# A change to a kernel

A Trainium2 kernel in raw Bass. Each change is traced through the code before it is run; then its result is given, and at the end why.

## The inputs

From the reference program:

~~~python
kernel_name = 'mk_cond_resid_d4_seqx_r4_1d0675'
~~~

The reference program's inputs, by name, type and shape:

~~~text
x: float32 [32, 256, 256]
cond_512: float32 [32, 128]
L0_cond_down_project: float32 [256, 64]
L0_cond_down_gamma: float32 [128, 64]
L0_cond_down_beta: float32 [128, 64]
L0_cond_up_project: float32 [64, 256]
L0_cond_up_gamma: float32 [128, 256]
L0_cond_up_beta: float32 [128, 256]
L1_cond_weight: float32 [256, 256]
L1_cond_bias: float32 [256]
L1_cond_affine_w: float32 [256, 128]
L1_cond_affine_b: float32 [256]
L2_cond_k_aff_w: float32 [256, 128]
L2_cond_k_aff_b: float32 [256]
L2_cond_k_w: float32 [256, 256]
L2_cond_k_b: float32 [256]
L2_cond_o_aff_w: float32 [256, 128]
L2_cond_o_aff_b: float32 [256]
L2_cond_o_w: float32 [256, 256]
L2_cond_o_b: float32 [256]
L3_cond_W_dec: float32 [128, 7710]
L3_cond_b_dec: float32 [7710]
L3_cond_V: float32 [30, 256]
~~~

## The kernel

This version passes the check below. Parts that the changes do not touch are left out, as marked.

~~~python
from contextlib import ExitStack
import numpy as np
import concourse.bass as bass
from concourse import mybir
F32 = mybir.dt.float32
ALU = mybir.AluOpType
ACT = mybir.ActivationFunctionType
AX = mybir.AxisListType
P = 128
C = 2
H, DH = 16, 16
G = 8
NG = 32
NQ = 4
NC = 4
CLAMP = 256.0
EPS = 1e-8
SETUP = 11392
UNROLL = 6
PA_STYLE1, PA_STYLEK, PA_DEMOD1, PA_N = 0, 2, 4, 6
PB_STYLEO, PB_DEMODO, PB_ULAST, PB_U = 0, 2, 4, 5
def build(nc, xT, condT, from_cond, w3T, columns, dproj, uproj, kb, wdec, bdec, bdec_last, vmat, ident, outT):
    B, _, _, S = xT.shape
    D = C * P
    HID = uproj.shape[0]
    K = vmat.shape[0]
    CD = condT.shape[0]
    GAIN = float(np.float32(1.0) / np.sqrt(CD).astype(np.float32))
    SCALE = 1.0 / float(np.sqrt(DH))
    KP = HID // 2 + 2
    PB_N = PB_U + C * K
    NROW = 2 * HID + 2 * D + D
    R_DG, R_DB, R_UG, R_UB, R_DK = 0, HID, 2 * HID, 2 * HID + D, 2 * HID + 2 * D
    W = C * S
    assert W == 512 and S == 2 * P and D == H * DH
    with ExitStack() as ctx:
        def sb(name, shape, dt=F32):
            return ctx.enter_context(nc.sbuf_tensor(name, shape, dt))
        def psum(name):
            return ctx.enter_context(nc.psum_tensor(name, [P, W], F32))
        def sem(name):
            return ctx.enter_context(nc.semaphore(name))
        rows_dram = nc.dram_tensor("rows_dram", [B, NROW], F32).ap()
        v_dram = nc.dram_tensor("v_dram", [2, P, W], F32).ap()
# ... lines 45 to 50 left out
        afb, b1s, obs = cols[:, 0:3], cols[:, 3], cols[:, 4]
        bds, bdl = sb("bds", [P, C, K]), sb("bdl", [P, 1])
        vms = sb("vms", [P, D])
# ... lines 54 to 56 left out
        pa, pb = sb("pa", [P, PA_N]), sb("pb", [P, 2, PB_N])
        wd, wu = sb("wd", [P, C, HID]), sb("wu", [HID, D])
        w1, wk, wo = sb("w1", [P, C, D]), sb("wk", [P, 2, C, D]), sb("wo", [P, 2, C, D])
# ... lines 60 to 62 left out
        x2 = sb("x2", [P, UNROLL, W])
        kx = sb("kx", [P, W])
# ... lines 65 to 71 left out
        sc, ex, pr, on, ot, zz, xo0 = (su[:, (D + 1) * K + W * n:(D + 1) * K + W * (n + 1)] for n in range(7))
        xo = [xo0, su[:, 0:W]]
        x3 = sb("x3", [P, 2, W])
        rr = sb("rr", [P, S])
# ... lines 76 to 84 left out
        def setup_columns(at, n):
            return su[:, at:at + n * C * B].rearrange("p (n c b) -> p n c b", n=n, c=C)
# ... lines 87 to 91 left out
        ps_h, ps_f, ps_1, ps_k = (psum(n) for n in ("ps_h", "ps_f", "ps_1", "ps_k"))
        ps_o = ps_k
        ps_g = ctx.enter_context(nc.psum_tensor("ps_g", [P, 4, W], F32))
        ps_s, ps_t, ps_a, ps_l = (ps_g[:, n, :] for n in range(4))
        LOW, LOWP = slice(HID, HID + K), slice(HID, HID + KP)
# ... lines 97 to 102 left out
        out_st = [sem("out_st0"), sem("out_st1")]
# ... lines 104 to 107 left out
        pa_ready, pb_ready, w1_ready, wo_ready = sem("pa_ready"), sem("pb_ready"), sem("w1_ready"), sem("wo_ready")
# ... lines 109 to 111 left out
        down_done, up_done, l1_done, key_done = sem("down_done"), sem("up_done"), sem("l1_done"), sem("key_done")
        hid_ready, x1_ready, y1_ready, yc_ready, x2_ready = (
            sem("hid_ready"), sem("x1_ready"), sem("y1_ready"), sem("yc_ready"), sem("x2_ready"))
        kx_ready, ct_ready, km_ready, vt_ready = sem("kx_ready"), sem("ct_ready"), sem("km_ready"), sem("vt_ready")
        s_done, max_ready, sd_ready, ex_ready = sem("s_done"), sem("max_ready"), sem("sd_ready"), sem("ex_ready")
        sum_ready, inv_ready, pr_ready = sem("sum_ready"), sem("inv_ready"), sem("pr_ready")
        pt_ready, am_ready = sem("pt_ready"), sem("am_ready")
        av_done, on_ready, t_done, ot_ready = sem("av_done"), sem("on_ready"), sem("t_done"), sem("ot_ready")
        o_done, z_ready, x3_ready = sem("o_done"), sem("z_ready"), sem("x3_ready")
        r_done, rr_ready, l3_done, xo_ready = sem("r_done"), sem("rr_ready"), sem("l3_done"), sem("xo_ready")
        def after(eng, s, b, per=1):
            if isinstance(b, int) and b < 0:
                return
            eng.wait_ge(s, (b + 1) * per if per > 1 else b + 1)
        def pair_count(b, par):
            return (b - par) * 8 + 16
        def quarters_count(b, slot):
            return (b - slot) * (8 * NQ) + 16 * NQ
        N_SMALL = 7
# ... lines 131 to 133 left out
        FIRST, LAST = 8, 26
        assert (LAST - FIRST) % UNROLL == 0 and LAST + 5 < B
        def has(b):
            return not isinstance(b, int) or 0 <= b < B
        def steps(eng, step):
            for i in range(-4, FIRST):
                step(i, i % UNROLL)
            with eng.Fori(FIRST, LAST - UNROLL + 1, UNROLL) as i:
                for j in range(UNROLL):
                    step(i + j, (FIRST + j) % UNROLL)
            for i in range(LAST, B + 2):
                step(i, i % UNROLL)
        block = ctx.enter_context(nc.Block())
        @block.sync
        def _(sp):
            sp.dma_start(cond[:, :], condT).then_inc(ld_cond, 16)
            sp.dma_start(fcs[:, 0:3 * D], from_cond[:, 0:3 * D]).then_inc(ld_cond, 16)
            sp.dma_start(cols[:, :, :], columns).then_inc(ld_cond, 16)
            sp.dma_start(w3s[:, :, :, :], w3T).then_inc(ld_w3, 16)
            small = [(dpj[:, :, :], dproj), (upj[:, :], uproj), (kbr[:, :], kb.to_broadcast([P, D])),
                     (bds[:, :, :], bdec), (bdl[LOW, :], bdec_last), (vms[LOW, :], vmat), (idn[:, :], ident)]
            assert len(small) == N_SMALL
            sp.wait_ge(zero_m, 1)
            for dst, src in small:
                sp.dma_start(dst, src).then_inc(ld_small, 16)
            sp.dma_start(xin[:, 0, :], xT[0].rearrange("p c s -> p (c s)")).then_inc(x_in[0], 16)
            sp.dma_start(xin[:, 1, :], xT[1].rearrange("p c s -> p (c s)")).then_inc(x_in[1], 16)
            sp.wait_ge(su_act, SA_ROWS)
            sp.dma_start(rows_dram[:, 0:R_DK], rows[:, 0:R_DK]).then_inc(rows_out, 16)
            sp.wait_ge(su_dve, SU_ROWS)
            sp.dma_start(rows_dram[:, R_DK:], rows[:, R_DK:]).then_inc(rows_out, 16)
            sp.wait_ge(rows_out, 32)
            def load(b, par):
                after(sp, x1_ready, b - 2)
                sp.dma_start(xin[:, par, :], xT[b].rearrange("p c s -> p (c s)")).then_inc(x_in[par], 16)
                if b >= 4:
                    after(sp, wk_ready, b - 2)
                after(sp, wd_ready, b - 2)
                after(sp, wu_ready, b - 2)
                sp.dma_start(bc[:, par, :], rows_dram[b:b + 1, :].to_broadcast([P, NROW])).then_inc(bc_in[par], 16)
            load(2, 0)
            load(3, 1)
            def keys_to_diagonal(b, slot):
                after(sp, ct_ready, b)
                after(sp, s_done, b - 2)
                for q in range(2):
                    for a in range(2):
                        part = slice(64 * q + a, 64 * q + 64, 2)
                        sp.dma_start(bk[part, slot, 2 * q + a, :], ct[part, :]).then_inc(bk_in[slot], 16)
            def values_out(b, slot):
                after(sp, vt_ready, b)
                if b >= 2:
                    sp.wait_ge(bv_in[slot], quarters_count(b - 2, slot))
                sp.dma_start(v_dram[slot], vt[:, slot, :]).then_inc(v_out[slot], 16)
            def values_to_diagonal(b, slot):
                sp.wait_ge(v_out[slot], pair_count(b, slot))
                after(sp, av_done, b - 2)
                by_quadrant = v_dram[slot].rearrange("(q r) (c f) -> c r q f", q=NQ, c=NC)
                for c in range(NC):
                    sp.dma_start(bv[32 * c:32 * c + 32, slot, c, :].rearrange("r (q f) -> r q f", q=NQ), by_quadrant[c]).then_inc(bv_in[slot], 16)
            sp.wait_ge(zero_k, 1)
            sp.wait_ge(zero_v, 1)
            keys_to_diagonal(0, 0)
            values_out(0, 0)
            for b in range(1, B):
                if b + 3 < B:
                    load(b + 3, (b + 1) % 2)
                keys_to_diagonal(b, b % 2)
                values_to_diagonal(b - 1, (b - 1) % 2)
                values_out(b, b % 2)
            values_to_diagonal(B - 1, (B - 1) % 2)
        @block.tensor
        def _(pe):
            pe.wait_ge(ld_cond, 16 * 3)
            for n in range(3):
                for c in range(C):
                    mm = pe.matmul(ps_h[:, (n * C + c) * B:(n * C + c + 1) * B], afs[n][:, c * P:(c + 1) * P],
                                   cond[:, :], start=True, stop=True, skip_group_check=True)
            mm.then_inc(su_pe, 1)
            first, second = (cond[:, b:b + 1].to_broadcast([CD, P]) for b in range(2))
            pe.wait_ge(ld_gamma, 16)
            pe.matmul(ps_f[:, 0:2 * HID], first, gbd, start=True, stop=True)
            pe.matmul(ps_1[:, :], first, gbu, start=True, stop=True).then_inc(su_pe, 1)
            pe.wait_ge(su_act, SA_SQK)
            pe.wait_ge(su_dve, SU_STY2)
            for c in range(C):
                mm = pe.matmul(ps_g[0:B, 0, 0:D], sty2[:, 1, c, :], x3[:, 0, c * D:(c + 1) * D],
                               start=(c == 0), stop=(c == C - 1))
            mm.then_inc(su_pe, 1)
            pe.matmul(ps_g[0:B, 1, 0:2 * HID], cond[:, :], gbd, start=True, stop=True)
            pe.matmul(ps_g[0:B, 2, :], cond[:, :], gbu, start=True, stop=True).then_inc(su_pe, 1)
            pe.wait_ge(su_act, SA_SQ)
            pe.wait_ge(ld_small, 16 * N_SMALL)
            def second_scales():
                pe.wait_ge(su_act, SA_ROWS)
                pe.matmul(ps_g[:, 2, 0:2 * HID], second, gbd, start=True, stop=True)
                pe.matmul(ps_l, second, gbu, start=True, stop=True).then_inc(su_pe, 1)
            def first_key_demodulations():
                pe.wait_ge(su_dve, SU_ROWS)
                for b in range(2):
                    mm = pe.matmul(ps_g[:, 0, b * D:(b + 1) * D], idn[0:B, b:b + 1].to_broadcast([B, P]), rows[:, R_DK:R_DK + D],
                                   start=True, stop=True)
                mm.then_inc(su_pe, 1)
            def variances(out, n, sq):
                for o in range(C):
                    for c in range(C):
                        mm = pe.matmul(out[:, o * B:(o + 1) * B], sq[:, c * D + o * P:c * D + (o + 1) * P], sty2[:, n, c, :],
                                       start=(c == 0), stop=(c == C - 1), skip_group_check=True)
                mm.then_inc(su_pe, 1)
            def decoder(c):
                pe.wait_ge(ld_wdec[c], 16 * 4)
                after(pe, dec_turned, c - 1)
                of_half = wds[:, c * P * K:(c + 1) * P * K].rearrange("p (q h n) -> p q h n", q=4, h=2)
                for h in range(2):
                    for q in range(4):
                        mm = pe.matmul(ps_g[32 * q:32 * q + 32, 2 + h, 0:16 * K], cond[:, :],
                                       of_half[:, q, h, :], start=True, stop=True, skip_group_check=True)
                mm.then_inc(dec_done, 1)
            def decoder_last():
                pe.matmul(ps_h[LOW, 0:B], wds[:, D * K:(D + 1) * K], cond[:, :], start=True, stop=True,
                          skip_group_check=True).then_inc(su_pe, 1)
            def last_row(b):
                return min(b, B - 1) if isinstance(b, int) else b
            def down_and_l3_in(b, par, b3, slot):
                if has(b):
                    after(pe, wd_ready, b)
                    pe.wait_ge(x_in[par], pair_count(b, par))
                    after(pe, hid_ready, b - 1)
                if has(b3):
                    after(pe, pb_ready, b3)
                    after(pe, x3_ready, b3)
                    after(pe, rr_ready, b3 - 1)
                for c in range(C):
                    if has(b):
                        for n in range(HID // 32):
                            mm = pe.matmul(ps_h[32 * n:32 * n + 32, 0:S], wd[:, c, 32 * n:32 * n + 32], xin[:, par, c * S:(c + 1) * S],
                                           start=(c == 0), stop=(c == C - 1), skip_group_check=True)
                        if c == C - 1:
                            mm.then_inc(down_done, 1)
                    if has(b3):
                        mm = pe.matmul(ps_h[LOW, 0:S], pb[:, slot, PB_U + c * K:PB_U + (c + 1) * K], x3[:, slot, c * S:(c + 1) * S],
                                       start=(c == 0), stop=(c == C - 1), skip_group_check=True)
                        if c == C - 1:
                            mm.then_inc(r_done, 1)
            def up_and_l3_out(b, b3):
                if has(b):
                    after(pe, wu_ready, b)
                    after(pe, hid_ready, b)
                    after(pe, x1_ready, b - 1)
                if has(b3):
                    after(pe, rr_ready, b3)
                    after(pe, xo_ready, b3 - 1)
                for c in range(C):
                    if has(b):
                        mm = pe.matmul(ps_f[:, c * S:(c + 1) * S], wu[:, c * P:(c + 1) * P], hid[:, :],
                                       start=True, stop=True, skip_group_check=True)
                        if c == C - 1:
                            mm.then_inc(up_done, 1)
                    if has(b3):
                        mm = pe.matmul(ps_l[:, c * S:(c + 1) * S], vms[LOWP, c * P:(c + 1) * P], rr[LOWP, :],
                                       start=True, stop=True, skip_group_check=True)
                        if c == C - 1:
                            mm.then_inc(l3_done, 1)
            def l1(b):
                after(pe, w1_ready, b)
                after(pe, x1_ready, b)
                after(pe, y1_ready, b - 1)
                for o in range(C):
                    for c in range(C):
                        mm = pe.matmul(ps_1[:, o * S:(o + 1) * S], w1[:, c, o * P:(o + 1) * P],
                                       x1[:, c * S:(c + 1) * S], start=(c == 0), stop=(c == C - 1),
                                       skip_group_check=True)
                mm.then_inc(l1_done, 1)
            def key(b, slot, par):
                after(pe, wk_ready, b)
# ... lines 309 to 311 left out
                for a in range(2):
                    for c in range(C):
                        mm = pe.matmul(ps_k[:, a * D:(a + 1) * D], x2[:, slot, c * S + a * P:c * S + (a + 1) * P],
                                       wk[:, par, c, :], start=(c == 0), stop=(c == C - 1), skip_group_check=True)
                mm.then_inc(key_done, 1)
            def scores(b, slot):
                after(pe, km_ready, b)
                pe.wait_ge(bk_in[slot], quarters_count(b, slot))
                after(pe, sd_ready, b - 1)
                for m in range(NG // NC):
                    for c in range(NC):
                        g = c * (NG // NC) + m
                        mm = pe.matmul(ps_s[32 * c:32 * c + 32, m * NQ * H:(m + 1) * NQ * H], km[:, 2 * H * g:2 * H * (g + 1)],
                                       bk[:, slot, :, H * g:H * g + H], start=True, stop=True, skip_group_check=True)
                mm.then_inc(s_done, 1)
            def attend(b, slot):
                pe.wait_ge(bv_in[slot], quarters_count(b, slot))
                after(pe, am_ready, b)
                after(pe, on_ready, b - 1)
                after(pe, dec_turned, min(b, 1))
                for m in range(NG // NQ):
                    for q in range(NQ):
                        g, v = m * NQ + q, q * (NG // NQ) + m
                        mm = pe.matmul(ps_a[32 * q:32 * q + 32, m * NC * DH:(m + 1) * NC * DH], am[:, 2 * H * g:2 * H * (g + 1)],
                                       bv[:, slot, :, DH * v:DH * v + DH], start=True, stop=True, skip_group_check=True)
                mm.then_inc(av_done, 1)
            def turn(b):
                after(pe, on_ready, b)
                after(pe, ot_ready, b - 1)
                for c in range(C):
                    for a in range(2):
                        mm = pe.transpose(ps_t[:, c * S + a * P:c * S + (a + 1) * P], on[:, a * D + c * P:a * D + (c + 1) * P], idn[:, :])
                mm.then_inc(t_done, 1)
            def out_proj(b, par):
                after(pe, wo_ready, b)
                after(pe, ot_ready, b)
                after(pe, z_ready, b - 1)
                after(pe, kx_ready, last_row(b + 3))
                for o in range(C):
                    for c in range(C):
                        mm = pe.matmul(ps_o[:, o * S:(o + 1) * S], wo[:, par, c, o * P:(o + 1) * P],
                                       ot[:, c * S:(c + 1) * S], start=(c == 0), stop=(c == C - 1),
                                       skip_group_check=True)
                mm.then_inc(o_done, 1)
            def fill(i, j):
                down_and_l3_in(i + 4, j % 2, i - 2, j % 2)
                if i == -4:
                    variances(ps_k, 0, x2[:, 0, :])
                if i == -2:
                    decoder(0)
                if has(i + 1):
                    scores(i + 1, (j + 1) % 2)
                up_and_l3_out(i + 4, i - 2)
                if has(i + 3):
                    key(i + 3, (j + 3) % UNROLL, (j + 1) % 2)
                if i == -4:
                    second_scales()
                l1(i + 4)
                if i == -4:
                    first_key_demodulations()
                    pe.wait_ge(bc1_ready, 2)
                    variances(ps_t, 2, x2[:, 1, :])
            def step(i, j):
                if i == B:
                    out_proj(i - 1, (j + 1) % 2)
                if i == 2:
                    pe.wait_ge(su_dve, SU_LAST)
                if has(i + 4) or has(i - 2):
                    down_and_l3_in(i + 4, j % 2, i - 2, j % 2)
                if has(i + 1):
                    scores(i + 1, (j + 1) % 2)
                if i == B - 1:
                    attend(i, j % 2)
                if has(i - 1) and i < B:
                    out_proj(i - 1, (j + 1) % 2)
                if has(i) and i < B - 1:
                    attend(i, j % 2)
                if has(i + 4) or has(i - 2):
                    up_and_l3_out(i + 4, i - 2)
                if has(i + 3):
                    key(i + 3, (j + 3) % UNROLL, (j + 1) % 2)
                if has(i):
                    turn(i)
                if has(i + 4):
                    l1(i + 4)
                if i == 0:
                    after(pe, on_ready, 0)
                    decoder(1)
                    decoder_last()
            for i in range(-4, 0):
                fill(i, i % UNROLL)
            for i in range(0, B + 2):
                step(i, i % UNROLL)
        @block.scalar
        def _(act):
            def load_decoder(c):
                ends = [c * P * K + n * 32 * K for n in range(4)] + [P * K if c == 0 else (D + 1) * K]
                for at, end in zip(ends, ends[1:]):
                    act.dma_start(wds[:, at:end], wdec[:, at:end]).then_inc(ld_wdec[c], 16)
            act.dma_start(fcs[:, 3 * D:], from_cond[:, 3 * D:]).then_inc(ld_gamma, 16)
            act.wait_ge(ld_w3, 16)
            act.activation(x3[:, 0, :], wks[:, :, :].rearrange("p c d -> p (c d)"), ACT.Square).then_inc(su_act, 1)
            act.activation(x2[:, 0, :], w1s[:, :, :].rearrange("p c d -> p (c d)"), ACT.Square)
            act.activation(x2[:, 1, :], wos[:, :, :].rearrange("p c d -> p (c d)"), ACT.Square).then_inc(su_act, 1)
            load_decoder(0)
            act.wait_ge(su_pe, SP_BC0)
            act.copy(bc[:, 0, 0:2 * HID], ps_f[:, 0:2 * HID])
            act.copy(bc[:, 0, R_UG:R_UG + 2 * D], ps_1[:, :]).then_inc(bc0_ready, 1)
            act.wait_ge(su_dve, SU_VARK)
            act.activation(rk1[:, :], rk0[:, :], ACT.Sqrt).then_inc(su_act, 1)
            act.wait_ge(su_pe, SP_ROWS)
            act.copy(rows[:, 0:2 * HID], ps_g[0:B, 1, 0:2 * HID])
            act.copy(rows[:, R_UG:R_UG + 2 * D], ps_g[0:B, 2, :]).then_inc(su_act, 1)
            def put_styles():
                act.wait_ge(su_dve, SU_STY)
                act.copy(pa_all[:, :, PA_STYLE1:PA_STYLE1 + 2].rearrange("p b c -> p c b"), sty[:, 0, :, :])
                act.copy(pa_all[:, :, PA_STYLEK:PA_STYLEK + 2].rearrange("p b c -> p c b"), sty[:, 1, :, :])
                act.copy(pb_all[:, :, PB_STYLEO:PB_STYLEO + 2].rearrange("p b c -> p c b"), sty[:, 2, :, :]).then_inc(su_act, 1)
                act.wait_ge(su_act, SA_STY)
                act.copy(pa[:, 0:PA_DEMOD1], pa_all[:, 0, 0:PA_DEMOD1]).then_inc(su_act, 1)
            def put_demodulation():
                act.wait_ge(su_dve, SU_DEMOD1)
                act.copy(pa[:, PA_DEMOD1:], pa_all[:, 0, PA_DEMOD1:]).then_inc(pa_ready, 1)
            def root(n, su):
                act.wait_ge(su_dve, su)
                act.activation(dt1[:, n, :, :], dem[:, n, :, :], ACT.Sqrt).then_inc(su_act, 1)
            def store(b, par):
                after(act, xo_ready, b)
                act.dma_start(outT[bass.ds(b, 1), :, :, :].rearrange("o p c s -> p (o c s)"), xo[par]).then_inc(out_st[par], 16)
            def mask_keys(b):
                if isinstance(b, int) and b == 0:
                    act.wait_ge(su_dve, SU_PAIR)
                after(act, ct_ready, b)
                after(act, s_done, b - 1)
                for x in range(2):
                    ins = act.activation(km[:, :].rearrange("p (u x h) -> p x u h", x=2, h=H)[:, x], ct[:, :].rearrange("p (u h) -> p u h", h=H), ACT.Copy, scale=odd[:, x:x + 1])
                ins.then_inc(km_ready, 1)
# ... lines 449 to 462 left out
            def first_wo():
                act.wait_ge(su_act, SA_STY)
                act.copy(pb[:, 0, 0:PB_DEMODO], pb_all[:, 0, 0:PB_DEMODO]).then_inc(pb0_ready, 1)
                act.wait_ge(pb0_ready, 1)
                scale_wo(0)
            def first_demodulation():
                act.wait_ge(su_dve, SU_DEMODO)
                act.copy(pb[:, 0, PB_DEMODO:PB_ULAST], pb_all[:, 0, PB_DEMODO:PB_ULAST]).then_inc(pb0_ready, 1)
                act.wait_ge(pb0_ready, 2)
            def first_decoder():
                act.wait_ge(dec_out, 2)
                act.wait_ge(su_dve, SU_LAST)
                act.copy(pb[:, 0, PB_ULAST:], pb_all[:, 0, PB_ULAST:]).then_inc(pb_ready, 1)
            def make_wo(b, par):
                after(act, r_done, b - 2)
                after(act, rr_ready, b - 2)
                act.copy(pb[:, par, :], pb_all[:, bass.ds(b, 1), :].rearrange("p o n -> p (o n)")).then_inc(pb_ready, 1)
                after(act, pb_ready, b)
                after(act, o_done, b - 2)
                scale_wo(par)
            def scale_wo(par):
                for c in range(C):
                    ins = act.activation(wo[:, par, c, :], wos[:, c, :], ACT.Copy, scale=pb[:, par, PB_STYLEO + c:PB_STYLEO + c + 1])
                ins.then_inc(wo_ready, 1)
            def relu(b):
                after(act, down_done, b)
                after(act, up_done, b - 1)
                act.activation(hid[:, :], ps_h[0:HID, 0:S], ACT.Relu).then_inc(hid_ready, 1)
            def y(b):
                after(act, l1_done, b)
                after(act, pa_ready, b)
                after(act, yc_ready, b - 1)
                for c in range(C):
                    ins = act.activation(y1[:, c * S:(c + 1) * S], ps_1[:, c * S:(c + 1) * S], ACT.Identity,
                                         scale=pa[:, PA_DEMOD1 + c:PA_DEMOD1 + c + 1], bias=b1s[:, c:c + 1])
                ins.then_inc(y1_ready, 1)
            def mask_probs(b):
                after(act, pt_ready, b)
                after(act, av_done, b - 1)
                for x in range(2):
                    ins = act.activation(am[:, :].rearrange("p (u x h) -> p x u h", x=2, h=H)[:, x], pt[:, :].rearrange("p (u h) -> p u h", h=H), ACT.Copy, scale=pair[:, x:x + 1])
                ins.then_inc(am_ready, 1)
            def exp(b):
                after(act, sd_ready, b)
                after(act, pr_ready, b - 1)
                after(act, sum_ready, b - 1)
                act.activation(ex, sc, ACT.Exp, scale=SCALE).then_inc(ex_ready, 1)
            def take_turned(b):
                after(act, t_done, b)
                after(act, o_done, b - 1)
                act.copy(ot, ps_t).then_inc(ot_ready, 1)
            def z(b, par):
                after(act, o_done, b)
                after(act, x3_ready, b - 1)
                for c in range(C):
                    ins = act.activation(zz[:, c * S:(c + 1) * S], ps_o[:, c * S:(c + 1) * S], ACT.Identity,
                                         scale=pb[:, par, PB_DEMODO + c:PB_DEMODO + c + 1], bias=obs[:, c:c + 1])
                ins.then_inc(z_ready, 1)
            def r(b, par):
                after(act, r_done, b)
                after(act, l3_done, b - 1)
                if isinstance(b, int) and b == 0:
                    act.wait_ge(zero_m, 3)
                act.activation(rr[LOW, :], ps_h[LOW, 0:S], ACT.Identity, bias=pb[LOW, par, PB_ULAST:PB_ULAST + 1]).then_inc(rr_ready, 1)
            def fill(i, j):
                relu(i + 4)
                if i == -4:
                    put_styles()
                put_parameters(i + 4)
                make_w1(i + 4)
                if i == -3:
                    root(1, SU_VARO)
                if i == -4:
                    load_decoder(1)
                    root(0, SU_VAR1)
                    act.wait_ge(su_pe, SP_BC1)
                    act.copy(bc[:, 1, 0:2 * HID], ps_g[:, 2, 0:2 * HID]).then_inc(bc1_ready, 1)
                    act.copy(bc[:, 1, R_UG:R_UG + 2 * D], ps_l).then_inc(bc1_ready, 1)
                    put_demodulation()
                if has(i + 1):
                    exp(i + 1)
                    mask_keys(i + 2)
                y(i + 4)
                if i == -3:
                    mask_keys(0)
                if i == -1:
                    mask_probs(0)
            def step(i, j):
                if isinstance(i, int) and i < 0:
                    fill(i, j)
                    return
                if isinstance(i, int) and i == B:
                    z(i - 1, (j + 1) % 2)
                if has(i + 4):
                    put_parameters(i + 4)
                if has(i + 4):
                    relu(i + 4)
                if has(i - 2):
                    r(i - 2, j % 2)
                if has(i + 4):
                    make_w1(i + 4)
                if has(i + 1):
                    exp(i + 1)
                if isinstance(i, int) and i == 1:
                    first_demodulation()
                if has(i - 1) and not (isinstance(i, int) and i == B):
                    z(i - 1, (j + 1) % 2)
                if has(i + 2):
                    mask_keys(i + 2)
                if isinstance(i, int) and i == 0:
                    first_wo()
                if isinstance(i, int) and i == 1:
                    first_decoder()
                if has(i) and not (isinstance(i, int) and i == 0):
                    make_wo(i, j % 2)
                if has(i):
                    take_turned(i)
                if has(i + 1):
                    mask_probs(i + 1)
                if has(i - 2):
                    store(i - 2, j % 2)
                if has(i + 4):
                    y(i + 4)
            steps(act, step)
            for par in range(2):
                act.wait_ge(out_st[par], 16 * B // 2)
        @block.gpsimd
        def _(pool):
            pool.memset(vms[:, :], 0.0).then_inc(zero_m, 1)
            pool.memset(pb_all[:, :, PB_ULAST:PB_N], 0.0).then_inc(zero_m, 1)
            pool.memset(rr[:, :], 0.0).then_inc(zero_m, 1)
            pool.memset(bk[:, :, :, :], 0.0).then_inc(zero_k, 1)
            def make_x2(b, slot):
                after(pool, yc_ready, b)
                after(pool, x1_ready, b)
                after(pool, x3_ready, b - UNROLL)
                after(pool, key_done, b - UNROLL)
                pool.tensor_tensor(x2[:, slot, :], x1[:, :], yc[:, :], ALU.add).then_inc(x2_ready, 1)
            def decoder_bias(c):
                pool.wait_ge(dec_turned, c + 1)
                pool.wait_ge(ld_small, 16 * N_SMALL)
                dst = pb_all[:, :, PB_U + c * K:PB_U + (c + 1) * K]
                pool.tensor_tensor(dst, dst, bds[:, c, :].unsqueeze(1).to_broadcast([P, B, K]), ALU.add).then_inc(dec_out, 1)
            def probs(b):
                after(pool, inv_ready, b)
                after(pool, ex_ready, b)
                after(pool, pt_ready, b - 1)
                pool.tensor_tensor(pr.rearrange("p (u j) -> p u j", j=H), ex.rearrange("p (u j) -> p u j", j=H),
                                   sinv[:, :].unsqueeze(2).to_broadcast([P, NG, H]), ALU.mult).then_inc(pr_ready, 1)
            def make_x3(b, slot, par):
                after(pool, z_ready, b)
                after(pool, x2_ready, b)
                after(pool, xo_ready, b - 2)
                pool.tensor_tensor(x3[:, par, :], x2[:, slot, :], zz, ALU.add).then_inc(x3_ready, 1)
            def make_wk(b, par):
                after(pool, pa_ready, b)
# ... lines 619 to 621 left out
                pool.tensor_tensor(wk[:, par, :, :], wks[:, :, :], bc[:, par, R_DK:R_DK + D].unsqueeze(1).to_broadcast([P, C, D]),
                                   ALU.mult).then_inc(wk_half, 1)
                after(pool, wk_half, b - 4)
                pool.tensor_tensor(wk[:, par, :, :], wk[:, par, :, :], pa[:, PA_STYLEK:PA_STYLEK + C].unsqueeze(2).to_broadcast([P, C, D]),
# ... lines 626 to 639 left out
            def scale_up(b, par):
                row = bc[:, par, :]
                if isinstance(b, int) and b == 1:
                    pool.wait_ge(bc1_ready, 2)
                after(pool, up_done, b - 1)
                pool.tensor_tensor(wu[:, :], upj[:, :], row[0:HID, R_UG:R_UG + D], ALU.mult).then_inc(wu_half, 1)
                after(pool, wu_half, b)
                pool.tensor_tensor(wu[:, :], wu[:, :], row[0:HID, R_UB:R_UB + D], ALU.add).then_inc(wu_ready, 1)
            def fill(i, j):
                scale_down(i + 5, (j + 1) % 2)
                scale_up(i + 5, (j + 1) % 2)
                if has(i + 1):
                    probs(i + 1)
                make_x2(i + 4, (j + 4) % UNROLL)
                if i == -1:
                    decoder_bias(0)
            def step(i, j):
                if isinstance(i, int) and i < 0:
                    fill(i, j)
                    return
                if has(i + 4):
                    make_wk(i + 4, j % 2)
                if has(i + 3) and not (isinstance(i, int) and i == 0):
                    make_x2(i + 3, (j + 3) % UNROLL)
                if isinstance(i, int) and i == 1:
                    decoder_bias(1)
                if has(i + 5):
                    scale_down(i + 5, (j + 1) % 2)
                if has(i + 1):
                    probs(i + 1)
                if has(i - 1):
                    make_x3(i - 1, (j - 1) % UNROLL, (j + 1) % 2)
                if has(i + 5):
                    scale_up(i + 5, (j + 1) % 2)
            pool.wait_ge(ld_small, 16 * N_SMALL)
            pool.wait_ge(bc0_ready, 1)
            scale_down(0, 0)
            scale_up(0, 0)
            pool.memset(bv[:, :, :, :], 0.0).then_inc(zero_v, 1)
            steps(pool, step)
        @block.vector
        def _(dve):
            count = [0]
            def setup(ins):
                count[0] += 1
                ins.then_inc(su_dve, 1)
                dve.wait_ge(su_dve, count[0])
            dve.wait_ge(su_pe, SP_STY)
            dve.wait_ge(ld_cond, 16 * 3)
            styles = ps_h[:, 0:3 * C * B].rearrange("p (n c b) -> p n c b", n=3, c=C)
# ... lines 690 to 698 left out
            def newton(var, root, tmp, out):
                yield dve.reciprocal(tmp, root)
                yield dve.tensor_tensor(root, tmp, tmp, ALU.mult)
                yield dve.scalar_tensor_tensor(out=root, in0=root, scalar=-0.5, in1=var, op0=ALU.mult, op1=ALU.mult)
                yield dve.scalar_tensor_tensor(out=out, in0=root, scalar=1.5, in1=tmp, op0=ALU.add, op1=ALU.mult)
# ... lines 704 to 710 left out
            def variances(n, ps, made):
                dve.wait_ge(su_pe, made)
                setup(dve.tensor_scalar(dem[:, n, :, :].rearrange("p c b -> p (c b)"), ps[:, 0:C * B], EPS, None, ALU.add))
# ... lines 714 to 724 left out
            def output_variances():
                variances(1, ps_t, SP_VARO)
                assert count[0] == SU_VARO
            def output_demodulation():
                demodulation(1, SA_ROOTO, pb_all[:, :, PB_DEMODO:PB_DEMODO + 2])
                assert count[0] == SU_DEMODO
# ... lines 731 to 736 left out
            def decoder_last():
                dve.wait_ge(zero_m, 2)
                dve.wait_ge(ld_small, 16 * N_SMALL)
                dve.wait_ge(su_pe, SP_LAST)
                setup(dve.tensor_scalar(pb_all[LOW, :, PB_ULAST], ps_h[LOW, 0:B], bdl[LOW, 0:1], None, ALU.add))
                assert count[0] == SU_LAST
# ... lines 743 to 767 left out
            def clip(b):
                after(dve, y1_ready, b)
                after(dve, x2_ready, b - 1)
                dve.tensor_scalar(yc[:, :], y1[:, :], -CLAMP, CLAMP, ALU.max, ALU.min).then_inc(yc_ready, 1)
# ... lines 772 to 777 left out
            def turn_keys(b, slot):
                after(dve, kx_ready, b)
                after(dve, km_ready, b - 1)
                if not isinstance(b, int) or b >= 1:
                    dve.wait_ge(bk_in[1 - slot], quarters_count(b - 1, 1 - slot))
                dve.transpose(ct[:, :].rearrange("p (u h) -> p h u", h=H),
                              kx[:, :].rearrange("p (a h d) -> p h d a", a=2, h=H)).then_inc(ct_ready, 1)
            def turn_values(b, slot):
                after(dve, kx_ready, b)
                if not isinstance(b, int) or b >= 2:
                    dve.wait_ge(v_out[slot], pair_count(b - 2, slot))
                dve.transpose(vt[:, slot, :].rearrange("p (u d) -> p d u", d=DH),
                              kx[:, :].rearrange("p (a j d) -> p d j a", a=2, j=H)).then_inc(vt_ready, 1)
            def softmax_max(b):
                after(dve, s_done, b)
                dve.tensor_reduce(smax[:, :], ps_s.rearrange("p (u j) -> p u j", j=H), AX.X, ALU.max).then_inc(max_ready, 1)
            def softmax_shift(b):
                after(dve, max_ready, b)
                after(dve, ex_ready, b - 1)
                dve.tensor_tensor(sc.rearrange("p (u j) -> p u j", j=H), ps_s.rearrange("p (u j) -> p u j", j=H),
                                  smax[:, :].unsqueeze(2).to_broadcast([P, NG, H]), ALU.subtract).then_inc(sd_ready, 1)
            def softmax_sum(b):
                after(dve, ex_ready, b)
                dve.tensor_reduce(ssum[:, :], ex.rearrange("p (u j) -> p u j", j=H), AX.X, ALU.add).then_inc(sum_ready, 1)
            def softmax_inverse(b):
                after(dve, sum_ready, b)
                after(dve, pr_ready, b - 1)
                dve.reciprocal(sinv[:, :], ssum[:, :]).then_inc(inv_ready, 1)
            def turn_probs(b):
                after(dve, pr_ready, b)
                after(dve, am_ready, b - 1)
                dve.transpose(pt[:, :].rearrange("p (v e) -> p v e", e=2 * H),
                              pr.rearrange("p (v a j) -> p v j a", a=2, j=H)).then_inc(pt_ready, 1)
            def turn_attended(b):
                after(dve, av_done, b)
                after(dve, t_done, b - 1)
                dve.transpose(on.rearrange("p (r h d) -> p d r h", r=2, h=H),
                              ps_a.rearrange("p (m c d) -> p d c m", c=NC, d=DH)).then_inc(on_ready, 1)
            def make_out(b, par):
                after(dve, l3_done, b)
                after(dve, x3_ready, b)
                if not isinstance(b, int) or b >= 2:
                    dve.wait_ge(out_st[par], (b - par) * 8)
                dve.tensor_tensor(xo[par], x3[:, par, :], ps_l, ALU.add).then_inc(xo_ready, 1)
            def fill(i, j):
                if i == -2:
                    turn_decoder(0)
                if has(i + 1):
                    softmax_max(i + 1)
                    softmax_shift(i + 1)
                make_x1(i + 4, j % 2)
                if i == -4:
                    first_demodulation()
                if has(i + 1):
                    softmax_sum(i + 1)
                    softmax_inverse(i + 1)
                make_wk(i + 4, j % 2)
                if has(i + 1):
                    turn_probs(i + 1)
                if has(i + 3):
                    take_keys(i + 3)
                if i == -1:
                    clip(i + 4)
                if has(i + 3):
                    turn_keys(i + 3, (j + 1) % 2)
                if i == -3:
                    output_demodulation()
                if i < -1:
                    clip(i + 4)
                if i == -4:
                    rows_of_pairs()
                    output_variances()
                if has(i + 3):
                    turn_values(i + 3, (j + 1) % 2)
            def step(i, j):
                if isinstance(i, int) and i < 0:
                    fill(i, j)
                    return
                if has(i + 3) and not (isinstance(i, int) and i == 0):
                    clip(i + 3)
                if isinstance(i, int) and i == 1:
                    turn_decoder(1)
                    decoder_last()
                if has(i + 1):
                    softmax_max(i + 1)
                    softmax_shift(i + 1)
                if has(i + 1):
                    softmax_sum(i + 1)
                    softmax_inverse(i + 1)
                if has(i):
                    turn_attended(i)
                if has(i + 4):
                    make_x1(i + 4, j % 2)
                if has(i - 2):
                    make_out(i - 2, j % 2)
                if has(i + 1):
                    turn_probs(i + 1)
                if has(i + 3):
                    take_keys(i + 3)
                    turn_keys(i + 3, (j + 1) % 2)
                    turn_values(i + 3, (j + 1) % 2)
            steps(dve, step)
def kernel(x, cond_512, L0_cond_down_project, L0_cond_down_gamma, L0_cond_down_beta, L0_cond_up_project,
           L0_cond_up_gamma, L0_cond_up_beta, L1_cond_weight, L1_cond_bias, L1_cond_affine_w, L1_cond_affine_b,
           L2_cond_k_aff_w, L2_cond_k_aff_b, L2_cond_k_w, L2_cond_k_b, L2_cond_o_aff_w, L2_cond_o_aff_b,
           L2_cond_o_w, L2_cond_o_b, L3_cond_W_dec, L3_cond_b_dec, L3_cond_V):
    import numpy as _np
    import concourse.bacc as _bacc
    from concourse import mybir as _mybir
    from concourse.bass_utils import run_bass_kernel_spmd as _run
    B, S, D = x.shape
    K = L3_cond_V.shape[0]
    def chunks(w):
        w = _np.asarray(w)
        return w.reshape(D // 128, 128, -1).transpose(1, 0, 2)
    def column(v):
        return _np.asarray(v).reshape(D // 128, 128).T
    arrays = {
        "xT": _np.asarray(x).transpose(0, 2, 1).reshape(B, D // 128, 128, S).transpose(0, 2, 1, 3),
        "condT": _np.asarray(cond_512).T,
        "from_cond": _np.concatenate([_np.asarray(L1_cond_affine_w).T, _np.asarray(L2_cond_k_aff_w).T,
                                      _np.asarray(L2_cond_o_aff_w).T, _np.asarray(L0_cond_down_gamma),
                                      _np.asarray(L0_cond_down_beta), _np.asarray(L0_cond_up_gamma),
                                      _np.asarray(L0_cond_up_beta)], 1),
        "w3T": _np.stack([chunks(_np.asarray(w).T) for w in (L1_cond_weight, L2_cond_k_w, L2_cond_o_w)], 1),
        "columns": _np.stack([column(v) for v in (L1_cond_affine_b, L2_cond_k_aff_b, L2_cond_o_aff_b,
                                                  L1_cond_bias, L2_cond_o_b)], 1),
        "dproj": chunks(L0_cond_down_project),
        "uproj": _np.asarray(L0_cond_up_project),
        "kb": _np.asarray(L2_cond_k_b).reshape(1, D),
        "wdec": _np.asarray(L3_cond_W_dec),
        "bdec": chunks(_np.asarray(L3_cond_b_dec)[:D * K].reshape(D, K)),
        "bdec_last": _np.asarray(L3_cond_b_dec)[D * K:].reshape(K, 1),
        "vmat": _np.asarray(L3_cond_V),
        "ident": _np.eye(128, dtype=_np.float32),
    }
    arrays = {n: _np.ascontiguousarray(a) for n, a in arrays.items()}
    nc = _bacc.Bacc("TRN2", target_bir_lowering=False, num_devices=1)
    args = [nc.dram_tensor(n, a.shape, _mybir.dt.from_np(a.dtype), kind="ExternalInput").ap() for n, a in arrays.items()]
    args.append(nc.dram_tensor("outT", arrays["xT"].shape, _mybir.dt.float32, kind="ExternalOutput").ap())
    build(nc, *args)
    r = _run(nc, [arrays], core_ids=[0])
    out = _np.asarray(r.results[0]["outT"])
    return out.transpose(0, 2, 1, 3).reshape(B, D, S).transpose(0, 2, 1)
~~~

## The check

Each version is built for the chip and then run in the instruction-level simulator with its race detector on. The run must end, and the outputs must be finite and agree with the reference within bounds. A version can fail by a data race, a semaphore race, a deadlock, NaN or inf, wrong values, a read of memory that it has not written, or a refusal by the build. The simulator fills memory that was never written with NaN and refuses most reads of bytes that still belong to an earlier tile.

## Change 1, to the kernel above

~~~diff
--- before.py
+++ after.py
@@ -118,6 +118,8 @@
         pt_ready, am_ready = sem("pt_ready"), sem("am_ready")
         av_done, on_ready, t_done, ot_ready = sem("av_done"), sem("on_ready"), sem("t_done"), sem("ot_ready")
         o_done, z_ready, x3_ready = sem("o_done"), sem("z_ready"), sem("x3_ready")
+        o_half, x2o_ready, x3_half = sem("o_half"), sem("x2o_ready"), sem("x3_half")
+        l3_half, xo_half = sem("l3_half"), sem("xo_half")
         r_done, rr_ready, l3_done, xo_ready = sem("r_done"), sem("rr_ready"), sem("l3_done"), sem("xo_ready")
         def after(eng, s, b, per=1):
             if isinstance(b, int) and b < 0:
@@ -141,7 +143,7 @@
             with eng.Fori(FIRST, LAST - UNROLL + 1, UNROLL) as i:
                 for j in range(UNROLL):
                     step(i + j, (FIRST + j) % UNROLL)
-            for i in range(LAST, B + 2):
+            for i in range(LAST, B - 3):
                 step(i, i % UNROLL)
         block = ctx.enter_context(nc.Block())
         @block.sync
@@ -202,6 +204,14 @@
                 values_to_diagonal(b - 1, (b - 1) % 2)
                 values_out(b, b % 2)
             values_to_diagonal(B - 1, (B - 1) % 2)
+            for b in range(B - 5, B - 1):
+                after(sp, xo_ready, b)
+                sp.dma_start(outT[b].rearrange("p c s -> p (c s)"), xo[b % 2]).then_inc(out_st[b % 2], 16)
+            for c in range(C):
+                sp.wait_ge(*((xo_half, 1) if c == 0 else (xo_ready, B)))
+                sp.dma_start(outT[B - 1][:, c, :], xo[(B - 1) % 2][:, c * S:(c + 1) * S]).then_inc(out_st[(B - 1) % 2], 16)
+            sp.wait_ge(out_st[0], 16 * B // 2)
+            sp.wait_ge(out_st[1], 16 * B // 2 + 16)
         @block.tensor
         def _(pe):
             pe.wait_ge(ld_cond, 16 * 3)
@@ -259,11 +269,17 @@
                     after(pe, wd_ready, b)
                     pe.wait_ge(x_in[par], pair_count(b, par))
                     after(pe, hid_ready, b - 1)
+                last = isinstance(b3, int) and b3 == B - 1
                 if has(b3):
                     after(pe, pb_ready, b3)
-                    after(pe, x3_ready, b3)
+                    if last:
+                        pe.wait_ge(x3_half, 1)
+                    else:
+                        after(pe, x3_ready, b3)
                     after(pe, rr_ready, b3 - 1)
                 for c in range(C):
+                    if last and c == 1:
+                        after(pe, x3_ready, b3)
                     if has(b):
                         for n in range(HID // 32):
                             mm = pe.matmul(ps_h[32 * n:32 * n + 32, 0:S], wd[:, c, 32 * n:32 * n + 32], xin[:, par, c * S:(c + 1) * S],
@@ -290,10 +306,15 @@
                         if c == C - 1:
                             mm.then_inc(up_done, 1)
                     if has(b3):
-                        mm = pe.matmul(ps_l[:, c * S:(c + 1) * S], vms[LOWP, c * P:(c + 1) * P], rr[LOWP, :],
+                        last = isinstance(b3, int) and b3 == B - 1
+                        if last and c == 1:
+                            after(pe, ot_ready, b3)
+                        mm = pe.matmul((ps_t if last and c == 1 else ps_l)[:, c * S:(c + 1) * S], vms[LOWP, c * P:(c + 1) * P], rr[LOWP, :],
                                        start=True, stop=True, skip_group_check=True)
                         if c == C - 1:
                             mm.then_inc(l3_done, 1)
+                        elif isinstance(b3, int) and b3 == B - 1:
+                            mm.then_inc(l3_half, 1)
             def l1(b):
                 after(pe, w1_ready, b)
                 after(pe, x1_ready, b)
@@ -343,15 +364,23 @@
                         mm = pe.transpose(ps_t[:, c * S + a * P:c * S + (a + 1) * P], on[:, a * D + c * P:a * D + (c + 1) * P], idn[:, :])
                 mm.then_inc(t_done, 1)
             def out_proj(b, par):
+                last = isinstance(b, int) and b == B - 1
                 after(pe, wo_ready, b)
                 after(pe, ot_ready, b)
-                after(pe, z_ready, b - 1)
-                after(pe, kx_ready, last_row(b + 3))
+                if last:
+                    after(pe, y1_ready, b)
+                    after(pe, x1_ready, b)
+                else:
+                    after(pe, z_ready, b - 1)
+                    after(pe, kx_ready, last_row(b + 3))
+                outs, turned = ((ps_1, ps_f), sc) if last else ((ps_o, ps_o), ot)
                 for o in range(C):
                     for c in range(C):
-                        mm = pe.matmul(ps_o[:, o * S:(o + 1) * S], wo[:, par, c, o * P:(o + 1) * P],
-                                       ot[:, c * S:(c + 1) * S], start=(c == 0), stop=(c == C - 1),
+                        mm = pe.matmul(outs[o][:, o * S:(o + 1) * S], wo[:, par, c, o * P:(o + 1) * P],
+                                       turned[:, c * S:(c + 1) * S], start=(c == 0), stop=(c == C - 1),
                                        skip_group_check=True)
+                    if last and o == 0:
+                        mm.then_inc(o_half, 1)
                 mm.then_inc(o_done, 1)
             def fill(i, j):
                 down_and_l3_in(i + 4, j % 2, i - 2, j % 2)
@@ -400,8 +429,34 @@
                     decoder_last()
             for i in range(-4, 0):
                 fill(i, i % UNROLL)
-            for i in range(0, B + 2):
+            for i in range(0, B - 3):
                 step(i, i % UNROLL)
+            def l3_in(b):
+                down_and_l3_in(B, 0, b, b % 2)
+            def l3_out(b):
+                up_and_l3_out(B, b)
+            l3_in(B - 5)
+            scores(B - 2, (B - 2) % 2)
+            out_proj(B - 4, (B - 4) % 2)
+            attend(B - 3, (B - 3) % 2)
+            scores(B - 1, (B - 1) % 2)
+            l3_out(B - 5)
+            turn(B - 3)
+            l3_in(B - 4)
+            out_proj(B - 3, (B - 3) % 2)
+            attend(B - 2, (B - 2) % 2)
+            l3_out(B - 4)
+            turn(B - 2)
+            attend(B - 1, (B - 1) % 2)
+            l3_in(B - 3)
+            turn(B - 1)
+            out_proj(B - 2, (B - 2) % 2)
+            l3_out(B - 3)
+            out_proj(B - 1, (B - 1) % 2)
+            l3_in(B - 2)
+            l3_out(B - 2)
+            l3_in(B - 1)
+            l3_out(B - 1)
         @block.scalar
         def _(act):
             def load_decoder(c):
@@ -509,8 +564,11 @@
                 act.activation(ex, sc, ACT.Exp, scale=SCALE).then_inc(ex_ready, 1)
             def take_turned(b):
                 after(act, t_done, b)
-                after(act, o_done, b - 1)
-                act.copy(ot, ps_t).then_inc(ot_ready, 1)
+                if isinstance(b, int) and b == B - 1:
+                    after(act, ex_ready, b)
+                else:
+                    after(act, o_done, b - 1)
+                act.copy(sc if isinstance(b, int) and b == B - 1 else ot, ps_t).then_inc(ot_ready, 1)
             def z(b, par):
                 after(act, o_done, b)
                 after(act, x3_ready, b - 1)
@@ -584,8 +642,25 @@
                 if has(i + 4):
                     y(i + 4)
             steps(act, step)
-            for par in range(2):
-                act.wait_ge(out_st[par], 16 * B // 2)
+            r(B - 5, (B - 5) % 2)
+            mask_keys(B - 1)
+            exp(B - 2)
+            z(B - 4, (B - 4) % 2)
+            make_wo(B - 3, (B - 3) % 2)
+            exp(B - 1)
+            take_turned(B - 3)
+            mask_probs(B - 2)
+            r(B - 4, (B - 4) % 2)
+            z(B - 3, (B - 3) % 2)
+            make_wo(B - 2, (B - 2) % 2)
+            mask_probs(B - 1)
+            take_turned(B - 2)
+            r(B - 3, (B - 3) % 2)
+            make_wo(B - 1, (B - 1) % 2)
+            take_turned(B - 1)
+            z(B - 2, (B - 2) % 2)
+            r(B - 2, (B - 2) % 2)
+            r(B - 1, (B - 1) % 2)
         @block.gpsimd
         def _(pool):
             pool.memset(vms[:, :], 0.0).then_inc(zero_m, 1)
@@ -677,6 +752,11 @@
             scale_up(0, 0)
             pool.memset(bv[:, :, :, :], 0.0).then_inc(zero_v, 1)
             steps(pool, step)
+            probs(B - 2)
+            make_x3(B - 4, (B - 4) % UNROLL, (B - 4) % 2)
+            probs(B - 1)
+            make_x3(B - 3, (B - 3) % UNROLL, (B - 3) % 2)
+            make_x3(B - 2, (B - 2) % UNROLL, (B - 2) % 2)
         @block.vector
         def _(dve):
             count = [0]
@@ -877,6 +957,45 @@
                     turn_keys(i + 3, (j + 1) % 2)
                     turn_values(i + 3, (j + 1) % 2)
             steps(dve, step)
+            softmax_max(B - 2)
+            softmax_shift(B - 2)
+            softmax_sum(B - 2)
+            softmax_inverse(B - 2)
+            turn_attended(B - 3)
+            softmax_max(B - 1)
+            softmax_shift(B - 1)
+            make_out(B - 5, (B - 5) % 2)
+            turn_probs(B - 2)
+            softmax_sum(B - 1)
+            softmax_inverse(B - 1)
+            turn_probs(B - 1)
+            turn_attended(B - 2)
+            make_out(B - 4, (B - 4) % 2)
+            turn_attended(B - 1)
+            b, par = B - 1, (B - 1) % 2
+            halves = [slice(c * S, (c + 1) * S) for c in range(C)]
+            after(dve, x2_ready, b)
+            after(dve, vt_ready, b)
+            for c in range(C):
+                ins = dve.tensor_scalar(kx[:, halves[c]], x2[:, b % UNROLL, halves[c]], obs[:, c:c + 1], None, ALU.add)
+            ins.then_inc(x2o_ready, 1)
+            make_out(B - 3, (B - 3) % 2)
+            after(dve, pb_ready, b)
+            after(dve, xo_ready, b - 2)
+            dve.wait_ge(x2o_ready, 1)
+            for c in range(C):
+                dve.wait_ge(*((o_half, 1) if c == 0 else (o_done, B)))
+                if c == 1:
+                    after(dve, x3_ready, b - 1)
+                ins = dve.scalar_tensor_tensor(out=x3[:, par, halves[c]], in0=(ps_1, ps_f)[c][:, halves[c]], scalar=pb[:, par, PB_DEMODO + c:PB_DEMODO + c + 1],
+                                               in1=kx[:, halves[c]], op0=ALU.mult, op1=ALU.add)
+                ins.then_inc(x3_half if c == 0 else x3_ready, 1)
+            make_out(B - 2, (B - 2) % 2)
+            dve.wait_ge(out_st[par], (b - par) * 8)
+            after(dve, x3_ready, b)
+            for c in range(C):
+                dve.wait_ge(*((l3_half, 1) if c == 0 else (l3_done, B)))
+                dve.tensor_tensor(xo[par][:, halves[c]], x3[:, par, halves[c]], (ps_l, ps_t)[c][:, halves[c]], ALU.add).then_inc(xo_half if c == 0 else xo_ready, 1)
 def kernel(x, cond_512, L0_cond_down_project, L0_cond_down_gamma, L0_cond_down_beta, L0_cond_up_project,
            L0_cond_up_gamma, L0_cond_up_beta, L1_cond_weight, L1_cond_bias, L1_cond_affine_w, L1_cond_affine_b,
            L2_cond_k_aff_w, L2_cond_k_aff_b, L2_cond_k_w, L2_cond_k_b, L2_cond_o_aff_w, L2_cond_o_aff_b,
~~~

### Trace

1. The diff, in order.
 - Five new semaphores: o_half, x2o_ready, x3_half, l3_half, xo_half.
 - `steps` now ends at `range(LAST, B - 3)`, for act, pool and dve.
 - sync: stores of rows B-5..B-1 and the final out_st waits.
 - tensor: `down_and_l3_in`, `up_and_l3_out` and `out_proj` get a last-row form (ps_1/ps_f, ps_t half 1, sc as input), and a hand-ordered tail.
 - scalar: `take_turned` sends the last row to sc; tail list; out_st waits removed.
 - pool: tail of probs and make_x3.
 - vector: tail list, with z and x3 of the last row made on the vector engine (kx, x3, xo in halves).

2. Size of B. `LAST + 5 < B` gives B >= 32; 32 is used for numbers below (an even B is assumed by the out_st totals too). The last common step is i=28. It does: PE l3_in(26), scores(29), out_proj(27), attend(28), l3_out(26), key(31), turn(28); act r(26), exp(29), z(27), mask_keys(30), make_wo(28), take_turned(28), mask_probs(29), store(26); pool make_x2(31), probs(29), make_x3(27); vector clip(31), softmax(29), turn_attended(28), make_out(26), turn_probs(29), take/turn keys and values (31). Everything indexed i+4 ended at i=27.

3. Is any old row step lost? Removed steps 29..33 owed: scores 30,31; out_proj 28..31; attend 29..31; turn 29..31; l3 27..31. The PE tail has each once. Act owes r 27..31, exp 30,31, z 28..31, mask_keys 31, make_wo 29..31, take_turned 29..31, mask_probs 30,31, store 27..31; all are listed except z(31), replaced on the vector engine, and the stores, moved to sync. Pool owes probs 30,31 and make_x3 28..31; only 31 is replaced. Vector lists softmax 30,31, turn_attended 29..31, turn_probs 30,31, make_out 27..30 and a split 31. Complete.

4. Does the reordered tail deadlock, first part? PE scores(31) now precedes l3_out(27); it needs km_ready 32, from act mask_keys(31), which needs s_done 31 (scores(30), earlier) and ct_ready 32 (step 28). Act's preceding r(27) needs r_done 28, PE's first tail item. scores(31) also needs sd_ready 31: vector shift(30), needing exp(29). Vector turn_attended(29) sits before softmax_max(31) and needs attend(29), before scores(31) on PE. Act exp(31) needs shift(31), then pr_ready 31 from probs(30); z(28) and make_wo(29) ahead of it need out_proj(28) and r_done 28. All run earlier.

5. Middle of the tail. Vector make_out(27) needs l3_out(27), which follows scores(31). turn_probs(30) then frees mask_probs(30), after take_turned(29) on act, which needs turn(29), right after l3_out(27). PE l3_in(28) needs make_x3(28) from z(28), already issued before exp(31). attend(30) needs mask_probs(30). mask_probs(31) needs turn_probs(31) and av_done 31 (attend(30)); turn_probs(31) needs probs(31) and am_ready 31. take_turned(30) needs turn(30), after l3_out(28), which needs r(28) on act, earlier. attend(31) needs on_ready 31, vector turn_attended(30), with t_done 30. No cycle.

6. End. turn(31) needs turn_attended(31), behind make_out(28), whose l3_done 29 comes from l3_out(28), earlier. Act make_wo(31) needs r_done 30, l3_in(29), before turn(31). z(30) follows take_turned(31), and out_proj(30) follows turn(31) on PE; out_proj(30) itself needs only ot_ready 31. l3_out(29) needs make_out(28). out_proj(31) needs wo_ready 32 and ot_ready 32. l3_in(30) needs make_x3(30), from z(30). l3_out(30) needs make_out(29), whose l3_done 30 is earlier. l3_in(31) needs x3_half, after out_proj(31), and rr_ready 31 from r(30). l3_out(31) needs make_out(30). The chain closes.

7. Does sync block? Store 27 sits behind values_to_diagonal(31), needing av_done 30: attend(29). That attend needs nothing from stores 27 onward. make_out(29) waits out_st[1] >= 28*8 = 224, store 27; no cycle.

8. out_st totals. Odd rows through 29: 15*16 = 240, matching `(b - par) * 8` at 31. The two halves add 32: 272 = `16 * B // 2 + 16`. Even: 16*16 = 256. The DMA page of the Trainium skill warns that two in-flight transfers on one semaphore let an intermediate count mislead. Store 27 issues after xo_ready 28, and make_out(27) had waited for 208, store 25; the same holds for 29. Only the two halves are in flight together, and the only later wait is for the whole sum.

9. PSUM for out_proj(31). Outputs are ps_1 half 0 and ps_f half 1; the last readers are y(31), closed by `after(pe, y1_ready, b)`, and make_x1(31), whose body is left out, but up_and_l3_out guards ps_f with the same x1_ready. The vector reads `(ps_1, ps_f)[c][:, halves[c]]`, the same halves. While it reads ps_1 after o_half, PE writes ps_f: another bank, so the PSUM page's collision rule is not met. Dropping z_ready and kx_ready is sound, as ps_o is untouched.

10. sc as turned data. Shift(31) wrote sc, exp(31) read it; take_turned waits ex_ready 32. No later softmax exists. out_proj(30) may still read ot; nothing overwrites it. PE reads sc after ot_ready 32. Could out_proj(30) pair with the wrong ot? Its data is row 30 in ot, unaffected.

11. kx reuse. Its readers turn_keys(31) and turn_values(31) precede on the vector queue, and vt_ready 32 is waited. x2 slot 31%6 = 1 is complete by x2_ready 32. The second half's increment, x2o_ready, closes the vector page's warning on same-engine read-after-write.

12. x3[:,1]. Row 29 readers: l3_in(29) finishes before l3_done 30, which make_out(29) waited for; `after(dve, xo_ready, b - 2)` covers that read itself. The scalar pb[:,1] is row 31 through pb_ready 32; make_wo(31) overwrote row 29 after r_done 30 and rr_ready 30. The value ps*demod + (x2 + bias) equals the old sum up to rounding. One PSUM input and an SBUF input: legal.

13. Does x3_ready with two incrementers race? Pool brings it to 31; the vector adds the 32nd after `after(dve, x3_ready, b - 1)`, that is >= 31. Ordered. This wait needs z(30), free of vector work beyond make_out(28).

14. l3 halves. l3_in(31) reads half 0 after x3_half, half 1 after x3_ready 32; start at c=0 and stop at c=1 remain one group in ps_h. l3_out(31): c=0 into ps_l after xo_ready 31 (make_out(30) read it), c=1 into ps_t after ot_ready 32 (take_turned(31) read it). The vector reads ps_l half 0 while PE writes ps_t: different banks of ps_g. x3 is reread after x3_ready 32. xo[1] is rewritten after out_st[1] >= 240; the half 0 store and the half 1 write are disjoint.

15. Names and build. The last-row tests use isinstance where act runs in Fori. Five semaphores are small against the 256 on the core, of which some are reserved; no memory is added. Bodies of key, take_keys and make_x1 are left out, but their calls do not move.

16. Weighing: no fault found. The riskiest access is out_proj(31) writing ps_1 and ps_f, closed by `after(pe, y1_ready, b)` and `after(pe, x1_ready, b)`; next is the x3_ready handover, closed by the wait for b - 1. The forecast is a pass.

Verdict before the run: it passes the check (chance of passing: 88 in 100).

### Result

The version passed the check.

## Why change 1 passed

A near version failed with a data race:

~~~text
PsumBankConflict: PSUM bank conflict (core 0): DVE READ(ps_1) and the earlier PE WRITE(ps_1) both use PSUM bank 2, partitions 0-31, and nothing orders them: the earlier instruction is PE instruction #2913 and engine DVE is only synchronized with PE instructions through #2911.
Prior Instruction I-4634 :  PE Matmult out=[dt.float32@ps_1_set+256:[[512, 128], [1, 256]]] in=[dt.float32@su_set+7966:[[11392, 128], [1, 256]], dt.float32@wo_set+896:[[1024, 128], [1, 128]]] start_tensor_calc=False stop_tensor_calc=True tile_size=(128, 128) tile_position=(0, 0)  update:S[o_done]++1
[cut]
~~~

From that version to this one:

~~~diff
--- before.py
+++ after.py
@@ -307,5 +307,8 @@
                             mm.then_inc(up_done, 1)
                     if has(b3):
-                        mm = pe.matmul(ps_l[:, c * S:(c + 1) * S], vms[LOWP, c * P:(c + 1) * P], rr[LOWP, :],
+                        last = isinstance(b3, int) and b3 == B - 1
+                        if last and c == 1:
+                            after(pe, ot_ready, b3)
+                        mm = pe.matmul((ps_t if last and c == 1 else ps_l)[:, c * S:(c + 1) * S], vms[LOWP, c * P:(c + 1) * P], rr[LOWP, :],
                                        start=True, stop=True, skip_group_check=True)
                         if c == C - 1:
@@ -367,11 +370,12 @@
                 if last:
                     after(pe, y1_ready, b)
+                    after(pe, x1_ready, b)
                 else:
                     after(pe, z_ready, b - 1)
                     after(pe, kx_ready, last_row(b + 3))
-                out, turned = (ps_1, sc) if last else (ps_o, ot)
+                outs, turned = ((ps_1, ps_f), sc) if last else ((ps_o, ps_o), ot)
                 for o in range(C):
                     for c in range(C):
-                        mm = pe.matmul(out[:, o * S:(o + 1) * S], wo[:, par, c, o * P:(o + 1) * P],
+                        mm = pe.matmul(outs[o][:, o * S:(o + 1) * S], wo[:, par, c, o * P:(o + 1) * P],
                                        turned[:, c * S:(c + 1) * S], start=(c == 0), stop=(c == C - 1),
                                        skip_group_check=True)
@@ -978,13 +982,13 @@
             make_out(B - 3, (B - 3) % 2)
             after(dve, pb_ready, b)
+            after(dve, xo_ready, b - 2)
             dve.wait_ge(x2o_ready, 1)
             for c in range(C):
                 dve.wait_ge(*((o_half, 1) if c == 0 else (o_done, B)))
-                ins = dve.scalar_tensor_tensor(out=x3[:, par, halves[c]], in0=ps_1[:, halves[c]], scalar=pb[:, par, PB_DEMODO + c:PB_DEMODO + c + 1],
+                if c == 1:
+                    after(dve, x3_ready, b - 1)
+                ins = dve.scalar_tensor_tensor(out=x3[:, par, halves[c]], in0=(ps_1, ps_f)[c][:, halves[c]], scalar=pb[:, par, PB_DEMODO + c:PB_DEMODO + c + 1],
                                                in1=kx[:, halves[c]], op0=ALU.mult, op1=ALU.add)
-                if c == 0:
-                    ins.then_inc(x3_half, 1)
-            after(dve, x3_ready, b - 1)
-            ins.then_inc(x3_ready, 1)
+                ins.then_inc(x3_half if c == 0 else x3_ready, 1)
             make_out(B - 2, (B - 2) % 2)
             dve.wait_ge(out_st[par], (b - par) * 8)
@@ -992,5 +996,5 @@
             for c in range(C):
                 dve.wait_ge(*((l3_half, 1) if c == 0 else (l3_done, B)))
-                dve.tensor_tensor(xo[par][:, halves[c]], x3[:, par, halves[c]], ps_l[:, halves[c]], ALU.add).then_inc(xo_half if c == 0 else xo_ready, 1)
+                dve.tensor_tensor(xo[par][:, halves[c]], x3[:, par, halves[c]], (ps_l, ps_t)[c][:, halves[c]], ALU.add).then_inc(xo_half if c == 0 else xo_ready, 1)
 def kernel(x, cond_512, L0_cond_down_project, L0_cond_down_gamma, L0_cond_down_beta, L0_cond_up_project,
            L0_cond_up_gamma, L0_cond_up_beta, L1_cond_weight, L1_cond_bias, L1_cond_affine_w, L1_cond_affine_b,
~~~

The easiest place to break is the last row's output projection, where the vector engine starts on half 0 while the tensor engine still produces half 1. `mm.then_inc(o_half, 1)` orders only half 0. What keeps this safe is `outs, turned = ((ps_1, ps_f), sc) if last else ((ps_o, ps_o), ot)`, with the read `in0=(ps_1, ps_f)[c][:, halves[c]]`: half 1 goes to another bank.

The near version put both halves in `ps_1`. Its message shows this. The prior matmul writes `ps_1_set+256`, which is half 1, and updates `o_done`; it is PE instruction #2913. The vector read was synchronized only through #2911, likely the matmul carrying `o_half`. The columns are disjoint but the bank is the same, bank 2.

The deciding rule is in the message and on the Trainium skill's PSUM page: accesses are kept apart by bank and quadrant, not by address, and a TensorE write against a VectorE read on disjoint columns collides on the chip too. The near version on a chip: not run.

The `l3_half` split had the same shape in `ps_l`; `(ps_l, ps_t)[c]` closes it. The near version also attached `ins.then_inc(x3_ready, 1)` to an instruction issued before the wait for row b - 1; the wait now precedes it. Neither is named by the message.

The trace in hindsight. The forecast was right. Step 9 decided it ("another bank"), and step 14 gave the same reason for `ps_l` and `ps_t`.

Step 6 is false at "out_proj(30) itself needs only ot_ready 31": it also waits for wo_ready 31, z_ready 30 and kx_ready 32, all from earlier work.

Step 13 is false at "free of vector work beyond make_out(28)": z(30) follows take_turned(31), which needs turn(31) and so `turn_attended(B - 1)`, one vector item after make_out(28). That item still precedes the wait, so no cycle arises.

Step 9 leaned on the left-out body of make_x1 for the last reader of `ps_f`. The pass settles in the simulator that doubt, the x3_ready handover and the tail's order.

To carry over. When a PSUM result is split so that one engine reads the first half while TensorE still writes the second, check that the halves lie in different banks (or quadrants); disjoint columns and a half-way semaphore are not enough. Where a second engine takes over a semaphore's last increment, check that its wait for the earlier count, or a wait on work that followed such a wait, is issued before the incrementing instruction.
